# A change to a kernel

A Trainium2 kernel in raw Bass. Each change is traced through the code before it is run; then its result is given, and at the end why.

## The inputs

From the reference program:

~~~python
kernel_name = 'mk_hybrid_d2_jaxref_r8_68a1e7'
~~~

The reference program's inputs, by name, type and shape:

~~~text
L0_attn_a_x: float32 [2, 512, 256]
L0_attn_a_Wq: float32 [256, 2048]
L0_attn_a_Wk: float32 [256, 2048]
L0_attn_a_Wv: float32 [256, 2048]
L0_attn_a_Wo: float32 [2048, 256]
L0_attn_a_betas: float32 [1, 16, 1, 128]
L0_attn_b_Wq: float32 [256, 2048]
L0_attn_b_bq: float32 [2048]
L0_attn_b_Wk: float32 [256, 2048]
L0_attn_b_bk: float32 [2048]
L0_attn_b_Wv: float32 [256, 2048]
L0_attn_b_bv: float32 [2048]
L0_attn_b_Wo: float32 [2048, 256]
L0_attn_b_bo: float32 [256]
L0_ffn_gate_w: float32 [8, 256]
L0_ffn_shared_gate_w: float32 [1, 256]
L0_ffn_shared_gate_up_w: float32 [1408, 256]
L0_ffn_shared_down_w: float32 [256, 704]
L0_ffn_w13: float32 [8, 352, 256]
L0_ffn_w2: float32 [8, 256, 176]
L1_attn_a_Wq: float32 [256, 256]
L1_attn_a_bq: float32 [256]
L1_attn_a_Wk: float32 [64, 256]
L1_attn_a_bk: float32 [64]
L1_attn_a_Wv: float32 [64, 256]
L1_attn_a_bv: float32 [64]
L1_attn_a_Wo: float32 [256, 256]
L1_attn_a_bo: float32 [256]
L1_attn_b_Wq: float32 [256, 256]
L1_attn_b_Wk: float32 [256, 64]
L1_attn_b_Wv: float32 [256, 64]
L1_attn_b_Wout: float32 [256, 256]
L1_ffn_gate_w: float32 [8, 256]
L1_ffn_w1: float32 [8, 256, 352]
L1_ffn_w2: float32 [8, 176, 256]
L1_ffn_sw1: float32 [176, 256]
L1_ffn_sw2: float32 [176, 256]
L1_ffn_sw3: float32 [256, 176]
~~~

## The kernel

This version passes the check below. Parts that the changes do not touch are left out, as marked.

~~~python
from contextlib import ExitStack
import concourse.bass as bass
from concourse import mybir
ALU = mybir.AluOpType
ACT = mybir.ActivationFunctionType
AX = mybir.AxisListType
F32 = mybir.dt.float32
F32R = mybir.dt.float32r
BF16 = mybir.dt.bfloat16
U32 = mybir.dt.uint32
I32 = mybir.dt.int32
P = 128
B, S, D = 2, 512, 256
TOK = B * S
NT = TOK // P
TB = S // P
DC = D // P
HALF = 512
NHALF = TOK // HALF
LN_EPS = 1e-5
NEG = -1e30
N_EXP, TOP_K, INTER = 8, 2, 176
# ... lines 23 to 25 left out
TILES = (TOK * TOP_K + N_EXP * (P - 1)) // P
SH_GATE, SH_UP, SH_DOWN = 0, DC * P, 2 * DC * P
# ... lines 28 to 30 left out
ROWS = TOP_K * NT
XG_RING, Y_RING = 8, 8
E_PART = EXP_COLS // 2
AT_ORDER = P
AT_OWNER = AT_ORDER + 2 * N_EXP * N_EXP
AT_SLOT = AT_OWNER + TILES * N_EXP
AT_TILE = AT_SLOT + P
AT_BLOCK = AT_TILE + TILES
AT_PART = AT_BLOCK + ROWS
TABLE_COLS = AT_PART + 1 + TILES
def f32(ap):
    return ap.bitcast(F32)
def spread(ap, n):
    return ap.unsqueeze(len(ap.shape)).broadcast_to([*ap.shape, n])
# ... lines 45 to 48 left out
        self.engine, self.sem, self.n = engine, sem, 0
# ... lines 50 to 58 left out
def keep_busy(pe, res, bank, n):
    for _ in range(n):
        pe.matmul(bank, res.zeros[:, 0:P], res.zeros[:], start=True, stop=True, skip_group_check=True)
# ... lines 62 to 77 left out
        self.res = res
# ... lines 79 to 95 left out
    def root(self, pool, half, ready=False):
        at = slice(half * TB, (half + 1) * TB)
# ... lines 98 to 105 left out
class Norm:
    def __init__(self, nc, ctx, sem, name, res, banks, xn=None, by_segment=False, measured="",
                 by_run=False):
        sb = lambda what, shape: ctx.enter_context(nc.sbuf_tensor(f"{name}_{what}", shape, F32))
        self.res, self.banks, self.by_segment, self.measured, self.by_run = res, banks, by_segment, measured, by_run
# ... lines 111 to 123 left out
    def normalise(self, dve):
        x, res = self.res.x, self.res
        for h in range(NHALF):
# ... lines 127 to 130 left out
            for t in range(h * TB, (h + 1) * TB):
                dve.tensor_scalar(self.xn[:, t, :], x[:, t, :], res.moments[:, t, 0:1], res.rstd[:, t:t + 1],
                                  ALU.subtract, ALU.mult).then_inc(self.normed, 1)
# ... lines 134 to 173 left out
    def high_part(self, act, k):
        act.wait_ge(self.turned, k + 1)
        act.activation(self.half_of(self.res.xh, k), self.turned_half(k), ACT.Copy).then_inc(self.hi_done, 1)
# ... lines 177 to 179 left out
def ffn_stage(nc, name, res, shared, experts, gate_w, routing, scratch, owner_is_gated, renormalise, measured, out, held_hi=None):
    n_shared = shared.shape[0]
    early = n_shared > 2
    n_first = n_shared - 2 if early else 1
    x_rows, y_rows = scratch
    with ExitStack() as ctx:
        sem = ctx.enter_context(Semaphores(nc, name))
        sb = lambda what, shape, dt=F32: ctx.enter_context(nc.sbuf_tensor(f"{name}_{what}", shape, dt))
# ... lines 188 to 190 left out
        banks = [ctx.enter_context(nc.psum_tensor(f"{name}_bank{i}", [P, HALF], F32)) for i in range(8)]
        acc, gate_bank, up_bank = banks[:4], (banks[4], banks[6]), (banks[5], banks[7])
        logit_bank, token_bank, rank_bank, list_bank = banks[0:2], banks[2], banks[3], banks[0]
        xt_bank, u_bank, ht_bank, y_bank = (banks[4], banks[7]), banks[5:7], banks[0:2], banks[2:4]
        norm = Norm(nc, ctx, sem, f"{name}_ln", res, [b[:] for b in banks[4:8]], measured=measured)
# ... lines 196 to 203 left out
        order = tables[:, AT_ORDER:AT_OWNER].rearrange("p (a e f) -> p a e f", a=2, e=N_EXP)
        tile_of_expert = tables[:, AT_OWNER:AT_SLOT].rearrange("p (i e) -> p i e", e=N_EXP)
        tile_iota = tables[:, AT_TILE:AT_BLOCK]
        block_id, partition = tables[:, AT_BLOCK:AT_PART], tables[:, AT_PART:AT_PART + 1]
        spare_row = tables[:, AT_PART + 1:AT_PART + 1 + TILES]
        earlier, ones, slot_iota = (sb(what, [P, P], BF16) for what in ("earlier", "ones", "slot_iota"))
# ... lines 210 to 244 stand in the diff
        tables_loaded, earlier_made = sem("tables_loaded"), sem("earlier_made")
        gate_loaded, gate_hi_done, gate_split = sem("gate_loaded"), sem("gate_hi_done"), sem("gate_split")
# ... lines 247 to 252 stand in the diff
        silu_done, h_done, h_hi_done, h_lo_done = sem("silu_done"), sem("h_done"), sem("h_hi_done"), sem("h_lo_done")
        acc_ready, acc_read, y_added = sem("acc_ready"), sem("acc_read"), sem("y_added")
        diagonal_done, second_added = sem("diagonal_done"), sem("second_added")
        by_vector = TOP_K if early else 1
# ... lines 257 to 265 left out
        at_once = min(3, n_shared)
        parts = n_shared - at_once + 1
        def final(engine, n):
            engine.wait_ge(acc_read, (4 if early else 0) + n + 1)
        def rows_of(n):
            return slice(P // 2, P) if n == n_shared - 1 else slice(0, P)
# ... lines 272 to 276 left out
        def _(sp):
            sp.dma_start(gate_raw[:], gate_w).then_inc(gate_loaded, 16)
            for n in range(n_shared):
                if n >= 3:
                    sp.wait_ge(raw_lo_done, n - 2)
# ... lines 282 to 302 left out
        def _(pool):
# ... lines 304 to 315 left out
            def scatter(i):
                pool.wait_ge(y_done, i + 1)
# ... lines 318 to 323 stand in the diff
                gather(i)
            for i in range(TILES):
# ... lines 326 to 329 left out
        def _(pe):
            def fill(bank, column, n, half):
                at = slice(half * HALF, (half + 1) * HALF)
                for c in range(DC):
                    w = slice(column + c * P, column + (c + 1) * P)
                    last = product(pe, bank[:], (w_hi[:, n % 3, w], w_lo[:, n % 3, w]),
                                   (res.xh[:, c, at], res.xl[:, c, at]), c == 0, c == DC - 1)
                return last
            def up(n, half):
                pe.wait_ge(raw_lo_done, n + 1)
                if n:
                    pe.wait_ge(silu_done, 2 * n + half - 1)
                if n == n_shared - 1:
                    pe.wait_ge(h_done, 2 * n + half - 1)
                fill(gate_bank[half], SH_GATE, n, half).then_inc(gate_ready, 1)
                if n == n_shared - 1:
                    return
# ... lines 347 to 352 stand in the diff
                    if n == 0 and early and t == 0:
                        pe.wait_ge(rows_known, 1)
                        clear_acc(acc[0:1])
                    at = slice(t * P, (t + 1) * P)
                    k = rows_of(n)
                    last = product(pe, acc[t // 2][:, t % 2 * D:(t % 2 + 1) * D],
                                   (h_hi[k, n % 2, at], h_lo[k, n % 2, at]),
# ... lines 360 to 367 left out
            def rank():
                pe.wait_ge(hits_done, 1)
                pe.matmul(rank_bank[:, 0:NT * N_EXP], earlier[:], hits[:].rearrange("p t e -> p (t e)"),
                          start=True, stop=False, skip_group_check=True)
                for t in range(NT):
                    later = NT - t
                    last = pe.matmul(rank_bank[:, (t + 1) * N_EXP:(NT + 1) * N_EXP], ones[:],
                                     hits[:, t:t + 1, :].broadcast_to([P, later, N_EXP]),
# ... lines 376 to 381 stand in the diff
                        last = pe.matmul(list_bank[:, 0:3 * TILES], slot_hit[:, j, :],
                                         tile_hit[:, j, :, :].rearrange("p a i -> p (a i)"),
                                         start=j == 0, stop=j == ROWS - 1, skip_group_check=True)
                last.then_inc(listed, 1)
            keep_busy(pe, res, rank_bank[:], 6 if measured == "moments" else 1)
            norm.tensor(pe)
            keep_busy(pe, res, rank_bank[:], 3)
# ... lines 389 to 403 left out
            up(0, 0)
            rank()
            up(0, 1)
            if early:
# ... lines 408 to 417 stand in the diff
                for n in range(2, n_first):
                    up(n, 0)
                    up(n, 1)
                    down(n - 1, False)
                down(n_first - 1, True)
            def turn_x(i):
                pe.wait_ge(xg_loaded[i % XG_RING], 16 * (i // XG_RING) + 16)
                if i < 2:
                    pe.wait_ge(h_done, 2 * n_first)
# ... lines 427 to 430 left out
            def expert_up(i):
                pe.wait_ge(xe_lo_done, i + 1)
                if i < 2:
                    pe.wait_ge(h_done, 2 * n_first)
# ... lines 435 to 441 left out
                last.then_inc(u_ready, 1)
            def turn_h(i):
# ... lines 444 to 449 stand in the diff
                last.then_inc(ht_ready, 1)
            def expert_down(i):
                pe.wait_ge(he_lo_done, i + 1)
                if i < 2 and early:
# ... lines 454 to 461 left out
            def find_owners(i):
                some = min(4, TILES - i)
# ... lines 464 to 483 left out
            for i in range(TILES):
# ... lines 485 to 488 left out
                expert_down(i)
                if i + 3 < TILES:
# ... lines 491 to 498 stand in the diff
            if not early:
                down(0, False)
            for n in range(n_first + 1, n_shared):
                up(n, 0)
                up(n, 1)
                down(n - 1, False)
# ... lines 505 to 511 stand in the diff
                        last = pe.matmul(acc[n][:, t % 2 * D:(t % 2 + 1) * D], weight_diagonal[:, t, :], yg[:, 1, t, :],
                                         start=False, stop=True, skip_group_check=True)
                    last.then_inc(second_added, 1)
            if out is None:
                keep_busy(pe, res, up_bank[0][:], 18 if early else 11)
        @block.scalar
        def _(act):
            def high(n):
                if n >= 3:
                    act.wait_ge(w_used, n - 2)
                act.wait_ge(raw_loaded[n % 3], 16 * (n // 3) + 16)
                act.activation(halves(n)[0], raw[:, n % 3, :], ACT.Copy).then_inc(raw_hi_done, 1)
            act.wait_ge(gate_loaded, 16)
# ... lines 525 to 536 stand in the diff
                act.activation(gate_exp[:], logits[:, :, N_EXP], ACT.Exp, scale=-1.0).then_inc(exp_done, 1)
            def shared_run(some):
                for n in some:
                    for half in range(NHALF):
# ... lines 541 to 557 stand in the diff
                    act.wait_ge(u_ready, i - 1)
                act.activation(xe_hi[:, i % 2, :], xt_bank[i % 2][:, 0:D], ACT.Copy).then_inc(xe_hi_done, 1)
            def silu_of(i):
# ... lines 561 to 563 left out
                act.activation(silu_e[:, i % 2, :], u_bank[i % 2][:, 0:INTER], ACT.Silu).then_inc(silu_e_done, 1)
            def h_out(i):
# ... lines 566 to 568 left out
                act.activation(he_hi[0:IHALF, i % 2, :], ht_bank[i % 2][0:IHALF, 0:D], ACT.Copy).then_inc(he_hi_done, 1)
            def y_out(i):
# ... lines 571 to 573 left out
                act.activation(y[:, i % Y_RING, :], y_bank[i % 2][:, 0:D], ACT.Copy).then_inc(y_done, 1)
# ... lines 575 to 581 left out
            for i in range(TILES):
                if i + 2 < TILES:
                    silu_of(i + 2)
                if i + 4 < TILES:
                    x_out(i + 4)
# ... lines 587 to 593 stand in the diff
            def low(n):
                hi, lo = halves(n)
                dve.wait_ge(raw_hi_done, n + 1)
                dve.tensor_tensor(lo, raw[:, n % 3, :], f32(hi), ALU.subtract).then_inc(raw_lo_done, 1)
            def h_of(n, half):
# ... lines 599 to 615 stand in the diff
            dve.wait_ge(gate_hi_done, 1)
            dve.tensor_tensor(gate_lo[:], gate_raw[:], f32(gate_hi[:]), ALU.subtract).then_inc(gate_split, 1)
# ... lines 618 to 623 stand in the diff
            dve.wait_ge(earlier_made, 3)
            dve.wait_ge(logits_back, 1)
            then(dve.tensor_copy(logits[:], token_bank[:, 0:NT * 16].rearrange("p (t g) -> p t g", g=16)[:, :, 0:GATES]))
            for t in range(NT):
                last = dve.max(top8[:, t, :], logits[:, t, 0:N_EXP])
            then(last)
# ... lines 630 to 638 stand in the diff
            if early:
                for n in range(1, at_once):
                    low(n)
            if early:
# ... lines 643 to 671 stand in the diff
            dve.wait_ge(listed, 1)
            found = list_bank[:, 0:3 * TILES].rearrange("p (a i) -> p a i", a=3)
            dve.scalar_tensor_tensor(spare[:], found[:, 2, :], 1.0, spare_row, ALU.subtract, ALU.mult).then_inc(spare_done, 1)
            then(dve.tensor_scalar(row[:], found[:, 0, :], float(P), float(ROWS * P), ALU.mult, ALU.add))
            then(dve.tensor_tensor(row[:], row[:], found[:, 1, :], ALU.add))
            dve.wait_ge(spare_done, 1)
            then(dve.tensor_tensor(to_row[:], row[:], spare[:], ALU.subtract))
            dve.tensor_scalar(from_row[:], to_row[:], TOK - 1, None, ALU.bitwise_and).then_inc(rows_known, 1)
            if not early:
                h_of(0, 0)
                h_of(0, 1)
            then(dve.tensor_reduce(upto[:], before[:, 1, :, :], AX.X, ALU.add))
            then(dve.tensor_tensor(passed[:], tile_of_expert, upto[:].unsqueeze(1).broadcast_to([P, TILES, N_EXP]),
                                   ALU.is_ge))
            then(dve.tensor_reduce(owner_f[:], passed[:], AX.X, ALU.add))
            dve.tensor_scalar(owner[:], owner_f[:], float(N_EXP - 1), None, ALU.min).then_inc(owner_done, 1)
# ... lines 688 to 694 stand in the diff
                        h_of(n, half)
                    for half in range(NHALF):
                        h_low(n, half)
                    if 1 <= n and n + 2 < n_shared:
                        low(n + 2)
            def add_shared(b, run):
                ends = n_shared if run == 2 or not early else n_first
# ... lines 702 to 717 left out
            def add_tiles(n):
                dve.wait_ge(y_back[n], 16 * TOP_K)
                if early:
                    dve.wait_ge(acc_read, n + 1)
                for k in range(by_vector):
                    for t in (2 * n, 2 * n + 1):
                        if k:
                            dve.wait_ge(y_added, 2 * by_vector * n + 2 * (k - 1) + t % 2 + 1)
                        dve.scalar_tensor_tensor(res.x[:, t, :], yg[:, k, t, :], token_w[:, t, k:k + 1], res.x[:, t, :],
                                                 ALU.mult, ALU.add).then_inc(y_added, 1)
            def measure(n):
                if out is None:
                    final(dve, n)
                    for t in (2 * n, 2 * n + 1):
# ... lines 732 to 756 stand in the diff
            def h_of_tile(i):
                dve.wait_ge(silu_e_done, i + 1)
                if i >= 2:
                    dve.wait_ge(ht_ready, i - 1)
                dve.tensor_tensor(h_e[:, i % 2, :], u_bank[i % 2][:, INTER:2 * INTER], silu_e[:, i % 2, :],
                                  ALU.mult).then_inc(h_e_done, 1)
# ... lines 763 to 783 left out
            for i in range(TILES):
                if i + 2 < TILES:
                    h_of_tile(i + 2)
                if i + 4 < TILES:
# ... lines 788 to 797 stand in the diff
            add_tiles(1)
            if early:
                h_of(n_shared - 1, 1)
                for half in range(NHALF):
                    h_low(n_shared - 1, half)
# ... lines 803 to 810 left out
HEADS, DH = 16, 128
# ... lines 812 to 817 left out
def wide_stage(nc, name, res, t, by_run):
    scale = 1.0 / DH ** 0.5
    with ExitStack() as ctx:
        sem = ctx.enter_context(Semaphores(nc, name))
        sb = lambda what, shape, dt=F32: ctx.enter_context(nc.sbuf_tensor(f"{name}_{what}", shape, dt))
        banks = [ctx.enter_context(nc.psum_tensor(f"{name}_bank{i}", [P, HALF], F32)) for i in range(8)]
# ... lines 824 to 829 left out
        probs = scratch[:].rearrange("p (u r) n -> p u r n", u=2)
# ... lines 831 to 838 left out
        neg_max, row_sum = sb("neg_max", [P, 4 * GROUP]), sb("row_sum", [P, 4 * GROUP])
# ... lines 840 to 851 left out
        scores_ready, max_done, exp_done, inverse_done, probs_done = (
            sem("scores_ready"), sem("max_done"), sem("exp_done"), sem("inverse_done"), sem("probs_done"))
# ... lines 854 to 874 left out
        def fills_of_step(i, b, h, more):
# ... lines 876 to 879 left out
            mine = [(i + b, 1 - b, kind, f) for kind, f in fills[n * h:n * (h + 1)]]
# ... lines 881 to 922 left out
        def _(pool):
# ... lines 924 to 945 left out
            pool.tensor_tensor(res.x[:], res.x[:], bo[:].unsqueeze(1).broadcast_to([P, NT, D]), ALU.add).then_inc(bo_added, 1)
# ... lines 947 to 960 left out
        def _(pe):
# ... lines 962 to 968 left out
            def fill(i, b, kind, f, bank):
                both = lambda c, at: (res.xh[:, c, at], res.xl[:, c, at])
                if kind == "k":
                    if f == 0:
                        pe.wait_ge(w_split[0], i + 1)
                    for c in range(DC):
                        last = product(pe, bank[:], weights(0, c, f * DH, DH), both(c, slice(b * S, (b + 1) * S)),
                                       c == 0, c == DC - 1)
                    last.then_inc(k_ready, 1)
                if kind == "q":
                    for j in range(2):
                        sub = slice((2 * f + j) * DH, (2 * f + j + 1) * DH)
                        for c in range(DC):
                            both_batches = tuple(x[:, c, :].rearrange("p (b n) -> p b n", b=B)[:, :, bass.ds(i * P, P)]
                                                 for x in (res.xh, res.xl))
                            last = product(pe, bank[:, j * B * P:(j + 1) * B * P], (wq_hi[:, c, sub], wq_lo[:, c, sub]),
                                           both_batches, j == 0 and c == 0, c == DC - 1)
                    last.then_inc(q_ready, 1)
                if kind == "v":
                    if f == 0:
                        pe.wait_ge(w_split[1], i + 1)
                    for c in range(DC):
                        last = product(pe, bank[:], both(c, slice(b * S + f * P, b * S + (f + 1) * P)),
                                       weights(1, c, 0, WIDE), c == 0, c == DC - 1)
                    last.then_inc(v_ready, 1)
# ... lines 994 to 1006 left out
            def scores(b, h, n, u):
                if u == 2:
                    pe.wait_ge(exp_done, 4 * n + 2)
# ... lines 1010 to 1039 left out
            def unit(i, b, more):
                U = B * i + b
                for h in range(GROUP):
# ... lines 1043 to 1052 left out
                    if follows:
                        pe.wait_ge(exp_done, 4 * n + 3)
# ... lines 1055 to 1058 left out
                    if follows:
                        pe.wait_ge(exp_done, 4 * n + 4)
# ... lines 1061 to 1097 left out
        def _(act):
            def high_q(a):
                act.wait_ge(wq_loaded[a], 16)
                act.activation(wq_hi[:, :, q_half(a)], wq_raw[:, :, q_half(a)], ACT.Copy).then_inc(wq_hi_done, 1)
# ... lines 1102 to 1104 left out
            act.activation(w_hi[:, 0, :], w_raw[:, 0, :], ACT.Copy).then_inc(k_hi_done, 1)
# ... lines 1106 to 1111 left out
            def exponentials(h, n, u):
                for r in UNIT_ROWS[u]:
                    act.wait_ge(max_done, 4 * n + max(r, 1) + 1)
                    act.activation(probs[:, h % 2, r, 0:(r + 1) * P], score_bank(h, r), ACT.Exp,
                                   bias=neg_max[:, 4 * h + r:4 * h + r + 1],
                                   accum_out=row_sum[:, 4 * h + r:4 * h + r + 1]).then_inc(exp_done, 1)
# ... lines 1118 to 1123 left out
            def unit(i, b, more):
                U = B * i + b
                for h in range(GROUP):
# ... lines 1127 to 1144 left out
                    act.activation(o_hi[:], o_bank[:], ACT.Copy).then_inc(o_hi_done, 1)
# ... lines 1146 to 1159 left out
        def _(dve):
# ... lines 1161 to 1175 left out
            dve.tensor_scalar(bq[:], bq[:], scale, None, ALU.mult).then_inc(bq_scaled, 1)
# ... lines 1177 to 1197 left out
            def normalise(h, n, u):
                for r in UNIT_ROWS[u]:
                    one = row_sum[:, 4 * h + r:4 * h + r + 1]
                    dve.wait_ge(exp_done, 4 * n + r + 1)
                    dve.reciprocal(one, one).then_inc(inverse_done, 1)
                    dve.wait_ge(inverse_done, 4 * n + r + 1)
                    mine = probs[:, h % 2, r, 0:(r + 1) * P]
                    dve.tensor_scalar(mine, mine, one, None, ALU.mult).then_inc(probs_done, 1)
# ... lines 1206 to 1255 left out
def causal_gqa_stage(nc, name, res, t, held_hi):
    RING = 4
    with ExitStack() as ctx:
        sem = ctx.enter_context(Semaphores(nc, name))
        sb = lambda what, shape, dt=F32: ctx.enter_context(nc.sbuf_tensor(f"{name}_{what}", shape, dt))
        pairs = [ctx.enter_context(nc.psum_tensor(f"{name}_pair{i}", [P, 2, HALF], F32)) for i in range(RING)]
        norm = Norm(nc, ctx, sem, f"{name}_ln", res, [pairs[k // 2][:, k % 2, :] for k in range(NHALF * DC)], measured="first")
# ... lines 1263 to 1271 left out
        ident, pick = sb("ident_r", [P, P], F32R), sb("pick", [P, P], F32R)
# ... lines 1273 to 1293 left out
        scores_ready, exp_done = sem("scores_ready"), sem("exp_done")
# ... lines 1295 to 1307 left out
        def ring_order():
            both = lambda kind, U, n, some=(0, 1): [(kind, U, n, h) for h in some]
            order = [("norm", 0), ("norm", 1), ("keys", 0), ("q", 0), ("values", 0)]
# ... lines 1311 to 1632 left out
        def _(dve):
# ... lines 1634 to 1697 left out
            def add_to_stream(n):
                b = OUTS[n][0] // PER_KV
                mine = res.x[:, b * TB:(b + 1) * TB, :]
# ... lines 1701 to 1769 left out
def rms_gqa_stage(nc, name, res, t):
    with ExitStack() as ctx:
        sem = ctx.enter_context(Semaphores(nc, name))
        sb = lambda what, shape, dt=F32: ctx.enter_context(nc.sbuf_tensor(f"{name}_{what}", shape, dt))
        banks = [ctx.enter_context(nc.psum_tensor(f"{name}_bank{i}", [P, HALF], F32)) for i in range(8)]
# ... lines 1775 to 1808 left out
        scores_ready, exp_done, o_ready, o_copied, sum_spread, inverse_done, o_done = (
# ... lines 1810 to 1853 left out
        def _(pe):
# ... lines 1855 to 1863 left out
            def fill(m):
                b, f = fills[m]
                release(ring(m))
                if m < 2:
                    pe.wait_ge(norm.lo_done, norm.ready(0))
                    pe.wait_ge(*((kv_split, 1) if m == 0 else (wq_split, 1)))
                if 2 <= m < 4:
                    pe.wait_ge(norm.lo_done, m + 1)
                if m == FILLS:
                    pe.wait_ge(norm.lo_done, norm.ready(1))
                for c in range(DC):
                    at = slice(c * P, (c + 1) * P)
                    w = pair(w_hi, w_lo, f, at) if f < PER_KV else pair(kv_hi, kv_lo, slice((2 * c + 1) * P, (2 * c + 2) * P))
                    last = product(pe, s_bank[ring(m) % 4][:], w, pair(res.xh, res.xl, c, batch(b)), c == 0, c == DC - 1)
                last.then_inc(fill_ready, 1)
# ... lines 1879 to 2018 left out
        def _(act):
# ... lines 2020 to 2045 left out
            for s in range(TB * UNITS):
# ... lines 2047 to 2052 left out
                for g in range(KV_HEADS):
                    act.wait_ge(scores_ready, 4 * s + g + 1)
                    act.activation(exps[:, s % 2, g, :], s_bank[g][:], ACT.Exp,
                                   scale=rms[:, b, 1, j:j + 1]).then_inc(exp_done, 1)
# ... lines 2057 to 2170 left out
SEG = 64
PAIRS = S // (2 * SEG)
SEGS = S // SEG
# ... lines 2174 to 2178 left out
def recurrent_stage(nc, name, res, t):
    scale = 1.0 / DH ** 0.5
    with ExitStack() as ctx:
        sem = ctx.enter_context(Semaphores(nc, name))
        sb = lambda what, shape, dt=F32: ctx.enter_context(nc.sbuf_tensor(f"{name}_{what}", shape, dt))
# ... lines 2184 to 2209 left out
        probs, probs_t = sb("probs", [P, 2, SEGS, SEG]), sb("probs_t", [P, PAIRS, P])
        neg_max, row_sum = sb("neg_max", [P, 2, SEGS]), sb("row_sum", [P, 2, SEGS])
# ... lines 2212 to 2225 left out
        scores_ready, max_done, exp_done, sum_inverse, probs_done = (
# ... lines 2227 to 2232 left out
        JOBS = [("v", 0), ("v", 1), ("q", 0), ("q", 1)]
# ... lines 2234 to 2324 left out
        def _(pe):
# ... lines 2326 to 2333 left out
            def fill(m, slot, bank, ready):
                h, half = divmod(m, 2)
                for c in range(DC):
                    w = slice(c * WIDE + h * DH, c * WIDE + (h + 1) * DH)
                    last = product(pe, bank[:], (w_hi[:, slot, w], w_lo[:, slot, w]),
                                   (res.xh[:, c, half_at(half)], res.xl[:, c, half_at(half)]), c == 0, c == DC - 1)
                last.then_inc(ready, 1)
# ... lines 2341 to 2358 left out
            def job(G, x, first):
                if x >= 4:
                    before, n = JOBS[x - 4]
# ... lines 2362 to 2507 left out
        def _(act):
# ... lines 2509 to 2517 left out
            def read_queries(G, seg, u):
                act.wait_ge(inverse_done, step(G, seg, u))
                for h in range(2):
                    last = act.activation(natural[:, seg, 2 * u + h, :], retrieved[u][:, 1, h, 0:DH], ACT.Copy,
                                          scale=inverse[:, u, 1, h:h + 1])
# ... lines 2523 to 2535 left out
            def dot_part(G, h):
                act.wait_ge(dot_ready, signals(GROUP * G + h + 1))
                for b in range(B):
                    last = act.activation(segments(dot[:])[:, SEGS * h:SEGS * (h + 1), b, :],
                                          work[2 + b][:].rearrange("p (s n) -> p s n", n=SEG), ACT.Copy,
                                          scale=rest_gate[:, G * GROUP + h:G * GROUP + h + 1])
# ... lines 2542 to 2612 left out
        def _(dve):
# ... lines 2614 to 2643 left out
            def deltas(G, seg, u):
                last_one = seg == SEGS - 1
                dve.wait_ge(retrieved_ready, step(G, seg, u))
                some = slice(1, 2) if last_one else slice(0, 2)
# ... lines 2648 to 2656 left out
            def remember(G, seg, u):
                mine = memory[:].rearrange("p (b h) n -> p b h n", b=B)[:, :, 2 * u:2 * u + 2, :]
# ... lines 2659 to 2752 left out
        sb = lambda what, dt: ctx.enter_context(nc.sbuf_tensor(f"{name}_{what}", [P, columns], dt))
        self.res, self.experts, self.parts, self.columns = res, experts, parts, columns
# ... lines 2755 to 2757 left out
    def piece(self, pool, n, expert, at, first=False):
# ... lines 2759 to 2774 left out
        sb = lambda what, shape, dt=F32: ctx.enter_context(nc.sbuf_tensor(what, shape, dt))
        self.x = sb("x", [P, NT, D])
        self.xh, self.xl = sb("xn_t_hi", [P, DC, TOK], F32R), sb("xn_t_lo", [P, DC, TOK], F32R)
        self.ident, self.by_token = sb("ident", [P, P]), sb("by_token", [P, P])
# ... lines 2779 to 2813 left out
def build_program(nc, t, out, stages=STAGES):
    with ExitStack() as ctx:
        res = Residual(nc, ctx)
        t = {**t, "x_mid": nc.dram_tensor("x_mid", (SEG, SEGS // 2, 2, B, D), F32, kind="Internal").ap()}
        for n in range(2):
            t[f"experts{n}_parts"] = [nc.dram_tensor(f"experts{n}_{part}", (N_EXP, P, EXP_COLS), F32, kind="Internal").ap()
# ... lines 2820 to 2847 left out
        at = slice(k * P, min((k + 1) * P, len(gate)))
# ... lines 2849 to 2866 left out
    at = 0
# ... lines 2868 to 2871 left out
def routing_layout(np):
    experts, some = np.arange(N_EXP), np.arange(P)
# ... lines 2874 to 2876 left out
    tiles = np.repeat(np.arange(TILES), N_EXP)
    row = np.concatenate([base.ravel(), upto.ravel(), tiles, some, np.arange(TILES),
                          np.arange(ROWS) - ROWS]).astype(np.float32)
    partition = some[:, None].astype(np.float32)
# ... lines 2881 to 2947 left out
    half = HD // 2
# ... lines 2949 to 2969 left out
~~~

## The check

Each version is built for the chip and then run in the instruction-level simulator with its race detector on. The run must end, and the outputs must be finite and agree with the reference within bounds. A version can fail by a data race, a semaphore race, a deadlock, NaN or inf, wrong values, a read of memory that it has not written, or a refusal by the build. The simulator fills memory that was never written with NaN and refuses most reads of bytes that still belong to an earlier tile.

## Change 1, to the kernel above

~~~diff
--- before.py
+++ after.py
@@ -210,35 +210,38 @@
         gate_raw = sb("gate_raw", [P, DC, P])
         gate_hi, gate_lo = sb("gate_hi", [P, DC, P], F32R), sb("gate_lo", [P, DC, P], F32R)
         logits_t = first_of("logits_t", [P, TOK])
+        silu, h_full = sb("silu", [P, NHALF, HALF]), sb("h_full", [P, NHALF, HALF])
+        weight_diagonal = None if early else sb("weight_diagonal", [P, NT, P])
+        assert early or n_shared == 2
+        silu_last, h_last = (silu, h_full) if early else (sb("silu_last", [P, NHALF, HALF]), weight_diagonal[:].rearrange("p (a t) q -> p a (t q)", a=NHALF))
+        last_bank = gate_bank if early else (banks[2], banks[1])
+        silu_of_chunk = lambda n: silu_last if n == n_shared - 1 else silu
+        h_of_chunk = lambda n: h_last if n == n_shared - 1 else h_full
         xe_hi, xe_lo = sb("xe_hi", [P, 2, D], F32R), sb("xe_lo", [P, 2, D], F32R)
         logits, shifted = sb("logits", [P, NT, GATES]), sb("shifted", [P, NT, N_EXP])
         probs, row_sum = sb("probs", [P, NT, N_EXP]), sb("row_sum", [P, NT])
         gate_exp = sb("gate_exp", [P, NT])
         top8, at8 = sb("top8", [P, NT, 8]), sb("at8", [P, NT, 8], U32)
-        at_f = sb("at_f", [P, NT, TOP_K])
         hit = sb("hit", [P, TOP_K, NT, N_EXP])
         hits = sb("hits", [P, NT, N_EXP], BF16)
         token_w, chosen = sb("token_w", [P, NT, TOP_K]), sb("chosen", [P, NT, TOP_K])
         full = sb("full", [P, N_EXP], I32)
-        tiles = sb("tiles", [P, N_EXP])
         before = sb("before", [P, 2, N_EXP, N_EXP])
         base, upto = sb("base", [P, N_EXP]), sb("upto", [P, N_EXP])
         slot, mine = sb("slot", [P, NT, N_EXP]), sb("mine", [P, TOP_K, NT, N_EXP])
         position = sb("position", [P, ROWS])
-        in_tile_int, in_tile, in_slot = sb("in_tile_int", [P, ROWS], I32), sb("in_tile", [P, ROWS]), sb("in_slot", [P, ROWS], BF16)
+        in_tile, in_slot = sb("in_tile", [P, ROWS], I32), sb("in_slot", [P, ROWS])
         slot_hit = sb("slot_hit", [P, ROWS, P], BF16)
         tile_hit = sb("tile_hit", [P, ROWS, 3, TILES], BF16)
         row, spare = sb("row", [P, TILES]), sb("spare", [P, TILES])
         to_row, from_row = sb("to_row", [P, TILES], I32), sb("from_row", [P, TILES], I32)
         passed, owner_f = sb("passed", [P, TILES, N_EXP]), sb("owner_f", [P, TILES])
         owner = sb("owner", [P, TILES], I32)
-        silu, h_full = sb("silu", [P, NHALF, HALF]), sb("h_full", [P, NHALF, HALF])
         h_hi, h_lo = sb("h_hi", [P, 2, TOK], F32R), sb("h_lo", [P, 2, TOK], F32R)
         yg = first_of("yg", [P, TOP_K, NT, D])
         xg, y = sb("xg", [P, XG_RING, D]), sb("y", [P, Y_RING, D])
         silu_e, h_e = sb("silu_e", [P, 2, INTER]), sb("h_e", [P, 2, INTER])
         he_hi, he_lo = sb("he_hi", [P, 2, 2 * P], F32R), sb("he_lo", [P, 2, 2 * P], F32R)
-        weight_diagonal = None if early else sb("weight_diagonal", [P, NT, P])
         raw_loaded = [sem(f"raw_loaded{i}") for i in range(3)]
         raw_hi_done, raw_lo_done = sem("raw_hi_done"), sem("raw_lo_done")
         w_used = sem("w_used")
@@ -247,6 +250,7 @@
         logits_ready, logits_copied, logits_back = sem("logits_ready"), sem("logits_copied"), sem("logits_back")
         shifted_done, exp_done, step = sem("shifted_done"), sem("exp_done"), sem("vector_step")
         hits_done, ranked, slot_hit_done, listed = sem("hits_done"), sem("ranked"), sem("slot_hit_done"), sem("listed")
+        tile_hit_done, blocks_done, lanes_done = sem("tile_hit_done"), sem("blocks_done"), sem("lanes_done")
         rows_known, owner_done, spare_done = sem("rows_known"), sem("owner_done"), sem("spare_done")
         x_stored = sem("x_stored")
         gate_ready, up_ready = sem("gate_ready"), sem("up_ready")
@@ -318,6 +322,8 @@
                 pool.indirect_dma_start(
                     out=y_rows[:, :], out_offset=bass.IndirectOffsetOnAxis(ap=to_row[:, i:i + 1].bitcast(U32), axis=0),
                     in_=y[:, i % Y_RING, :], in_offset=None).then_inc(y_stored[i % Y_RING], 16)
+            pool.wait_ge(tile_hit_done, 1)
+            pool.tensor_tensor(tile_hit[:, :, 0, :], tile_hit[:, :, 2, :], spread(block_id, TILES), ALU.mult).then_inc(blocks_done, 1)
             pool.wait_ge(x_stored, 16 * NHALF)
             pool.wait_ge(rows_known, 1)
             for i in range(XG_RING):
@@ -347,6 +353,9 @@
                 if n:
                     pe.wait_ge(h_done, 2 * n + half - 1)
                 fill(up_bank[half], SH_UP, n, half).then_inc(up_ready, 1)
+            def up_last(half):
+                pe.wait_ge(raw_lo_done, n_shared)
+                fill(last_bank[half], SH_GATE, n_shared - 1, half).then_inc(gate_ready, 1)
             def down(n, last_of_run, order=range(NT)):
                 for t in order:
                     pe.wait_ge(h_lo_done, 2 * n + t // TB + 1)
@@ -376,6 +385,8 @@
                                      start=False, stop=t == NT - 1, skip_group_check=True)
                 last.then_inc(ranked, 1)
             def list_rows():
+                pe.wait_ge(blocks_done, 1)
+                pe.wait_ge(lanes_done, 1)
                 for h in range(2):
                     pe.wait_ge(slot_hit_done, h + 1)
                     for j in range(h * ROWS // 2, (h + 1) * ROWS // 2):
@@ -408,10 +419,11 @@
                 up(1, 0)
                 up(1, 1)
             else:
-                keep_busy(pe, res, banks[1][:], 9)
+                up_last(0)
             list_rows()
             if not early:
-                keep_busy(pe, res, banks[1][:], 20)
+                up_last(1)
+                keep_busy(pe, res, banks[3][:], 12)
             if early:
                 clear_acc(acc[1:])
                 down(0, False, (2, 3, 4, 5, 6, 7, 0, 1))
@@ -444,6 +456,8 @@
                 pe.wait_ge(h_e_done, i + 1)
                 if i < 2 and early:
                     pe.wait_ge(acc_read, i + 1)
+                elif i == 1:
+                    pe.wait_ge(h_done, 2 * n_shared)
                 for c in range(2):
                     last = pe.transpose(ht_bank[i % 2][0:IHALF, c * P:(c + 1) * P],
                                         h_e[:, i % 2, c * IHALF:(c + 1) * IHALF], res.ident[:])
@@ -491,8 +505,9 @@
                     expert_up(i + 3)
             pe.wait_ge(xe_lo_done, TILES)
             pe.wait_ge(h_e_done, TILES)
-            up(n_first, 0)
-            up(n_first, 1)
+            if early:
+                up(n_first, 0)
+                up(n_first, 1)
             pe.wait_ge(he_lo_done, TILES)
             pe.wait_ge(y_done, TILES)
             clear_acc()
@@ -505,7 +520,7 @@
             keep_busy(pe, res, up_bank[0][:], 3 if early else 0)
             down(n_shared - 1, early)
             if not early:
-                pe.wait_ge(diagonal_done, 1)
+                pe.wait_ge(diagonal_done, 2)
                 for n in range(NT // 2):
                     pe.wait_ge(y_back[n], 16 * TOP_K)
                     for t in (2 * n, 2 * n + 1):
@@ -525,12 +540,15 @@
             act.activation(gate_hi[:], gate_raw[:], ACT.Copy).then_inc(gate_hi_done, 1)
             norm.scalar(act)
             high(0)
+            if not early:
+                high(1)
             for half in range(NHALF):
                 act.wait_ge(logits_ready, half + 1)
                 act.activation(logits_t[:, half * HALF:(half + 1) * HALF], logit_bank[half][:],
                                ACT.Copy).then_inc(logits_copied, 1)
-            for n in range(1, at_once):
-                high(n)
+            if early:
+                for n in range(1, at_once):
+                    high(n)
             act.wait_ge(shifted_done, 1)
             act.activation(probs[:], shifted[:], ACT.Exp).then_inc(exp_done, 1)
             if owner_is_gated:
@@ -541,17 +559,38 @@
                         act.wait_ge(gate_ready, 2 * n + half + 1)
                         if n:
                             act.wait_ge(h_done, 2 * n + half - 1)
-                        act.activation(silu[rows_of(n), half, :], gate_bank[half][0:P // 2, :] if n == n_shared - 1 else gate_bank[half][:],
+                        act.activation(silu_of_chunk(n)[rows_of(n), half, :], last_bank[half][0:P // 2, :] if n == n_shared - 1 else gate_bank[half][:],
                                        ACT.Silu).then_inc(silu_done, 1)
                     if n >= 2:
                         act.wait_ge(w_used, n - 1)
                     for half in range(NHALF):
                         act.wait_ge(h_done, 2 * n + half + 1)
-                        act.activation(h_hi[rows_of(n), n % 2, half * HALF:(half + 1) * HALF], h_full[rows_of(n), half, :],
+                        act.activation(h_hi[rows_of(n), n % 2, half * HALF:(half + 1) * HALF], h_of_chunk(n)[rows_of(n), half, :],
                                        ACT.Copy).then_inc(h_hi_done, 1)
                     if 1 <= n and n + 2 < n_shared:
                         high(n + 2)
-            shared_run(range(n_first))
+            def silu_half(n, half):
+                act.wait_ge(gate_ready, 2 * n + half + 1)
+                act.activation(silu_of_chunk(n)[rows_of(n), half, :], last_bank[half][0:P // 2, :] if n == n_shared - 1 else gate_bank[half][:],
+                               ACT.Silu).then_inc(silu_done, 1)
+            def high_half(n, half):
+                act.wait_ge(h_done, 2 * n + half + 1)
+                act.activation(h_hi[rows_of(n), n % 2, half * HALF:(half + 1) * HALF], h_of_chunk(n)[rows_of(n), half, :],
+                               ACT.Copy).then_inc(h_hi_done, 1)
+            def mark_lanes():
+                act.wait_ge(tile_hit_done, 1)
+                act.activation(tile_hit[:, :, 1, :], tile_hit[:, :, 2, :], ACT.Copy, scale=partition).then_inc(lanes_done, 1)
+            if early:
+                mark_lanes()
+                shared_run(range(n_first))
+            else:
+                silu_half(0, 0)
+                silu_half(0, 1)
+                mark_lanes()
+                silu_half(1, 0)
+                silu_half(1, 1)
+                high_half(0, 0)
+                high_half(0, 1)
             def x_out(i):
                 act.wait_ge(xt_ready, i + 1)
                 if i >= 2:
@@ -587,7 +626,10 @@
                 if i + 1 < TILES:
                     h_out(i + 1)
                 y_out(i)
-            shared_run(range(n_first, n_shared))
+                if not early and i in (2, 3):
+                    high_half(1, i - 2)
+            if early:
+                shared_run(range(n_first, n_shared))
         @block.vector
         def _(dve):
             then = Chain(dve, step)
@@ -599,17 +641,17 @@
                 dve.wait_ge(silu_done, 2 * n + half + 1)
                 if n < n_shared - 1:
                     dve.wait_ge(up_ready, 2 * n + half + 1)
-                if n:
+                if n and early:
                     dve.wait_ge(h_hi_done, 2 * n + half - 1)
                     dve.wait_ge(h_lo_done, 2 * n + half - 1)
-                k, up_rows = rows_of(n), (gate_bank if n == n_shared - 1 else up_bank)[half]
-                dve.tensor_tensor(h_full[k, half, :], up_rows[k, :], silu[k, half, :], ALU.mult).then_inc(h_done, 1)
+                k, up_rows = rows_of(n), (last_bank if n == n_shared - 1 else up_bank)[half]
+                dve.tensor_tensor(h_of_chunk(n)[k, half, :], up_rows[k, :], silu_of_chunk(n)[k, half, :], ALU.mult).then_inc(h_done, 1)
             def h_low(n, half):
                 at = slice(half * HALF, (half + 1) * HALF)
                 dve.wait_ge(h_hi_done, 2 * n + half + 1)
                 dve.wait_ge(h_done, 2 * n + half + 1)
                 k = rows_of(n)
-                dve.tensor_tensor(h_lo[k, n % 2, at], h_full[k, half, :], f32(h_hi[k, n % 2, at]),
+                dve.tensor_tensor(h_lo[k, n % 2, at], h_of_chunk(n)[k, half, :], f32(h_hi[k, n % 2, at]),
                                   ALU.subtract).then_inc(h_lo_done, 1)
             norm.statistics(dve)
             norm.normalise(dve)
@@ -618,6 +660,8 @@
             norm.low_parts(dve)
             dve.memset(ones[:], 1.0).then_inc(earlier_made, 1)
             low(0)
+            if not early:
+                low(1)
             dve.wait_ge(tables_loaded, 16)
             dve.tensor_copy(earlier[:], tables[:, 0:P]).then_inc(earlier_made, 1)
             dve.tensor_copy(slot_iota[:], tables[:, AT_SLOT:AT_TILE]).then_inc(earlier_made, 1)
@@ -630,9 +674,8 @@
             for t in range(NT):
                 last = dve.max_index(at8[:, t, :], top8[:, t, :], logits[:, t, 0:N_EXP])
             then(last)
-            then(dve.tensor_copy(at_f[:], at8[:, :, 0:TOP_K]))
             then(dve.tensor_tensor(hit[:].rearrange("p k t e -> p t k e"), res.iota[:].unsqueeze(2).broadcast_to([P, NT, TOP_K, N_EXP]),
-                                   spread(at_f[:], N_EXP), ALU.is_equal))
+                                   spread(at8[:, :, 0:TOP_K], N_EXP), ALU.is_equal))
             dve.tensor_tensor(hits[:], hit[:, 0, :, :], hit[:, 1, :, :], ALU.add).then_inc(hits_done, 1)
             dve.tensor_tensor(shifted[:], logits[:, :, 0:N_EXP], top8[:, :, 0:1].broadcast_to([P, NT, N_EXP]),
                               ALU.subtract).then_inc(shifted_done, 1)
@@ -643,29 +686,23 @@
                 h_of(0, 0)
                 h_of(0, 1)
             dve.wait_ge(ranked, 1)
-            then(dve.tensor_scalar(full[:], rank_bank[:, NT * N_EXP:(NT + 1) * N_EXP], float(P - 1), None,
-                                   ALU.add))
-            then(dve.tensor_scalar(full[:], full[:], 7, None, ALU.logical_shift_right))
-            then(dve.tensor_copy(tiles[:], full[:]))
-            then(dve.tensor_tensor(before[:], order, tiles[:].unsqueeze(1).unsqueeze(1).broadcast_to([P, 2, N_EXP, N_EXP]),
+            then(dve.tensor_scalar(full[:], rank_bank[:, NT * N_EXP:(NT + 1) * N_EXP], (P - 1) / 2, 1.0 / P,
+                                   ALU.add, ALU.mult))
+            then(dve.tensor_tensor(before[:], order, full[:].unsqueeze(1).unsqueeze(1).broadcast_to([P, 2, N_EXP, N_EXP]),
                                    ALU.mult))
             then(dve.tensor_reduce(base[:], before[:, 0, :, :], AX.X, ALU.add))
             then(dve.tensor_tensor(slot[:], rank_bank[:, 0:NT * N_EXP].rearrange("p (t e) -> p t e", e=N_EXP),
                                    base[:].unsqueeze(1).broadcast_to([P, NT, N_EXP]), ALU.add))
             then(dve.tensor_tensor(mine[:], hit[:], slot[:].unsqueeze(1).broadcast_to([P, TOP_K, NT, N_EXP]), ALU.mult))
             then(dve.tensor_reduce(position[:].rearrange("p (k t) -> p k t", k=TOP_K), mine[:], AX.X, ALU.add))
-            then(dve.tensor_copy(in_tile_int[:], position[:]))
-            then(dve.tensor_scalar(in_tile_int[:], in_tile_int[:], 7, None, ALU.logical_shift_right))
-            then(dve.tensor_copy(in_tile[:], in_tile_int[:]))
-            dve.scalar_tensor_tensor(in_slot[:], in_tile[:], -float(P), position[:], ALU.mult, ALU.add)
-            then(dve.tensor_tensor(tile_hit[:, :, 2, :], tile_iota.unsqueeze(1).broadcast_to([P, ROWS, TILES]),
-                                   spread(in_tile[:], TILES), ALU.is_equal))
-            dve.tensor_tensor(tile_hit[:, :, 0, :], tile_hit[:, :, 2, :], spread(block_id, TILES), ALU.mult)
-            then(dve.tensor_scalar(tile_hit[:, :, 1, :], tile_hit[:, :, 2, :], partition, None, ALU.mult))
+            then(dve.tensor_scalar(in_tile[:], position[:], -(P - 1) / 2, 1.0 / P, ALU.add, ALU.mult))
+            dve.tensor_tensor(tile_hit[:, :, 2, :], tile_iota.unsqueeze(1).broadcast_to([P, ROWS, TILES]),
+                              spread(in_tile[:], TILES), ALU.is_equal).then_inc(tile_hit_done, 1)
+            then(dve.scalar_tensor_tensor(in_slot[:], in_tile[:], -float(P), position[:], ALU.mult, ALU.add))
             for h in range(2):
-                some = slice(h * ROWS // 2, (h + 1) * ROWS // 2)
-                dve.tensor_tensor(slot_hit[:, some, :], slot_iota[:].unsqueeze(1).broadcast_to([P, ROWS // 2, P]),
-                                  spread(in_slot[:, some], P), ALU.is_equal).then_inc(slot_hit_done, 1)
+                for j in range(h * ROWS // 2, (h + 1) * ROWS // 2):
+                    last = dve.tensor_scalar(slot_hit[:, j, :], slot_iota[:], in_slot[:, j:j + 1], None, ALU.is_equal)
+                last.then_inc(slot_hit_done, 1)
             if early:
                 h_low(0, 0)
                 h_low(0, 1)
@@ -688,7 +725,8 @@
             if not early:
                 h_low(0, 0)
                 h_low(0, 1)
-                low(1)
+                h_of(1, 0)
+                h_of(1, 1)
             def shared_run(some):
                 for n in some:
                     for half in range(NHALF):
@@ -732,25 +770,33 @@
                         following.stats(dve, t)
                     if n == 1:
                         following.moments(dve, 0)
-            shared_run(range(1, n_first))
-            dve.wait_ge(exp_done, 2 if owner_is_gated else 1)
-            then(dve.tensor_reduce(row_sum[:], probs[:], AX.X, ALU.add))
-            then(dve.reciprocal(row_sum[:], row_sum[:]))
-            then(dve.tensor_tensor(probs[:], probs[:], spread(row_sum[:], N_EXP), ALU.mult))
-            for k in range(TOP_K):
-                last = dve.tensor_tensor(mine[:, k, :, :], hit[:, k, :, :], probs[:], ALU.mult)
-            then(last)
-            then(dve.tensor_reduce(chosen[:].rearrange("p t k -> p k t"), mine[:], AX.X, ALU.add))
-            if renormalise:
-                then(dve.tensor_tensor(row_sum[:], chosen[:, :, 0], chosen[:, :, 1], ALU.add))
-                then(dve.tensor_scalar(row_sum[:], row_sum[:], 1e-20, None, ALU.add))
+            def softmax():
+                dve.wait_ge(exp_done, 2 if owner_is_gated else 1)
+                then(dve.tensor_reduce(row_sum[:], probs[:], AX.X, ALU.add))
                 then(dve.reciprocal(row_sum[:], row_sum[:]))
-                then(dve.tensor_tensor(token_w[:], chosen[:], spread(row_sum[:], TOP_K), ALU.mult))
-            else:
-                then(dve.tensor_copy(token_w[:], chosen[:]))
-            if not early:
-                dve.tensor_tensor(weight_diagonal[:], res.ident[:].unsqueeze(1).broadcast_to([P, NT, P]), spread(token_w[:, :, 1], P),
+                then(dve.tensor_tensor(probs[:], probs[:], spread(row_sum[:], N_EXP), ALU.mult))
+            def choose():
+                for k in range(TOP_K):
+                    last = dve.tensor_tensor(mine[:, k, :, :], hit[:, k, :, :], probs[:], ALU.mult)
+                then(last)
+                then(dve.tensor_reduce(chosen[:].rearrange("p t k -> p k t"), mine[:], AX.X, ALU.add))
+            def weigh():
+                if renormalise:
+                    then(dve.tensor_tensor(row_sum[:], chosen[:, :, 0], chosen[:, :, 1], ALU.add))
+                    then(dve.tensor_scalar(row_sum[:], row_sum[:], 1e-20, None, ALU.add))
+                    then(dve.reciprocal(row_sum[:], row_sum[:]))
+                    then(dve.tensor_tensor(token_w[:], chosen[:], spread(row_sum[:], TOP_K), ALU.mult))
+                else:
+                    then(dve.tensor_copy(token_w[:], chosen[:]))
+            def diagonal(half):
+                some = slice(half * TB, (half + 1) * TB)
+                dve.tensor_tensor(weight_diagonal[:, some, :], res.ident[:].unsqueeze(1).broadcast_to([P, TB, P]), spread(token_w[:, some, 1], P),
                                   ALU.mult).then_inc(diagonal_done, 1)
+            if early:
+                shared_run(range(1, n_first))
+                softmax()
+                choose()
+                weigh()
             if owner_is_gated:
                 then(dve.tensor_scalar(gate_exp[:], gate_exp[:], 1.0, None, ALU.add))
                 then(dve.reciprocal(gate_exp[:], gate_exp[:]))
@@ -788,10 +834,21 @@
                     low_x(i + 4)
                 if i + 1 < TILES:
                     low_h(i + 1)
-            for half in range(NHALF):
-                h_of(n_first, half)
-            for half in range(NHALF):
-                h_low(n_first, half)
+                if not early and i in (4, 5):
+                    h_low(1, i - 4)
+                if not early and i == 7:
+                    softmax()
+                if not early and i == 8:
+                    choose()
+                if not early and i == 9:
+                    weigh()
+                if not early and i in (11, 12):
+                    diagonal(i - 11)
+            if early:
+                for half in range(NHALF):
+                    h_of(n_first, half)
+                for half in range(NHALF):
+                    h_low(n_first, half)
             add_tiles(0)
             if early:
                 h_of(n_shared - 1, 0)
~~~

### Trace

1. The hunks, in order.
- Allocations: `silu`, `h_full` and `weight_diagonal` move up. `silu_last` is new. `h_last` aliases `weight_diagonal` when not early. `last_bank` is `(banks[2], banks[1])` when not early. `at_f`, `tiles` and `in_tile_int` go; `in_tile` becomes I32, `in_slot` F32.
- New semaphores: `tile_hit_done`, `blocks_done`, `lanes_done`.
- Pool writes `tile_hit[:, :, 0, :]`.
- PE: `up_last` is new; `list_rows` gains two waits; not early, `up_last(0/1)` surround `list_rows`; `keep_busy` moves to `banks[3]`; `turn_h(1)` waits on `h_done`; the late `up(n_first, ·)` is early only; `diagonal_done` goes to 2.
- ACT: `high(1)` comes earlier; `silu_half`, `high_half` and `mark_lanes` (plane 1 of `tile_hit`) are new.
- DVE: `h_of` drops two waits when not early; `low(1)` comes earlier; `at8` is used directly; the shifts become rounded multiplies; `slot_hit` is written row by row; softmax, weights and diagonal move into the tile loop.

2. Numbers. `TILES = (2048 + 8·127) // 128 = 3064 // 128 = 23`, `ROWS = 16`, `NT = 8`, `TB = 4`. Not early: `n_shared = 2`, `n_first = 1`, `at_once = 2`. `h_last` has 2 × (4·128) = 2 × 512 columns, the shape of `h_full`. Loop indices 2 to 12 lie below 23.

3. `banks[2]` is `token_bank` and now `last_bank[0]`. Does `up_last(0)` overwrite logits that DVE still reads? `rank()` precedes it on PE and waits `hits_done >= 1`. DVE increments `hits_done` after `then(dve.tensor_copy(logits[:], token_bank...))`. `Chain` is left out; it is constructed on the `step` semaphore. That wait closes the suspicion.

4. `banks[1]` is `logit_bank[1]` and `last_bank[1]`. ACT's copy increments `logits_copied`; the lines that produce `logits_back` are left out. The old `keep_busy(banks[1], 9)` wrote this bank even earlier than `up_last(1)` now does, and `logits_back` precedes `hits_done` on DVE. No new exposure arises here.

5. `keep_busy(banks[3], 12)` writes `rank_bank`. The last DVE read is `then(slot = rank_bank + base)`, ahead of `in_tile`, `tile_hit_done` and `slot_hit_done`. `list_rows` waits on those before `keep_busy` is issued, so the read has finished.

6. Later PE writers of `banks[1]` and `banks[2]`. `ht_bank[1] = banks[1]`: `turn_h(1)` waits `h_done >= 4`, and `h_of(1,1)` is the fourth increment, after `silu_done >= 4`. `y_bank[0] = banks[2]`: `expert_down(0)` waits `he_lo_done >= 1`, incremented by DVE in the tile section, and the left-out `low_h` depends on `ht_ready`. On PE `turn_h(1)` may come after `expert_down(0)`, but `turn_h(0)` waits `h_e_done >= 1`. That increment belongs to a DVE instruction behind `h_of(1,0)`. The Trainium skill, "PSUM — Partial Sum Buffer", states that the VectorE queue is strict FIFO, so a later DVE completion covers that earlier read. Most of `find_owners` is left out.

7. ACT and DVE on one `last_bank`: ACT reads partitions 0:64, DVE 64:128 after `silu_done >= 2n+half+1`. They are ordered and lie in different quadrants.

8. Counts, not early. `gate_ready`: up(0,0)=1, up(0,1)=2, up_last=3,4; `silu_half` waits 1,2,3,4. `h_done`: h_of(0,0),(0,1),(1,0),(1,1) give 1 to 4. `h_hi_done`: high_half (0,0),(0,1) give 1,2; (1,0),(1,1) at i = 2,3 give 3,4. `h_low` waits 1,2 and, at i = 4,5, 3,4. `raw_lo_done` reaches 2 at the early `low(1)`, which waits `raw_hi_done >= 2` from the early `high(1)`. Each semaphore has one incrementing engine.

9. Deadlock, not early. ACT: exp, silu(0,0), silu(0,1), `mark_lanes`, silu(1,·), high_half(0,·). PE: up(0,0), rank, up(0,1), up_last(0), list_rows. Of the printed waits, the up fills for n = 0 need no DVE result but `raw_lo_done` and `hits_done`. DVE reaches `tile_hit_done` needing only `ranked`. `list_rows` then gets `lanes_done` and `blocks_done`. DVE after `listed`: h_of(0,·) needs silu 1,2; h_low(0,·) needs high_half(0,·), behind silu(1,1), which needs up_last(1), issued straight after `list_rows`. h_of(1,·) needs silu 3,4. Pool does its multiply before `rows_known`; its earlier lines are left out. No cycle shows.

10. Deadlock, early. ACT runs `mark_lanes()` before `shared_run(range(n_first))`. DVE order:
`if early: h_of(0, 0); h_of(0, 1)`, then `dve.wait_ge(ranked, 1)`, then the chain to `tile_hit_done`.
The hunk context shows `h_of(0, 0)` and `h_of(0, 1)` indented under the `if early:` at line 642, directly above `dve.wait_ge(ranked, 1)`. `h_of(0, 0)` begins `dve.wait_ge(silu_done, 1)`. `silu_done` is first incremented in ACT's `shared_run`, at n = 0, half = 0. ACT reaches it only after `act.wait_ge(tile_hit_done, 1)` in `mark_lanes`. `tile_hit_done` is incremented only by the DVE `is_equal`, which stands after `h_of(0, 0)` in DVE's stream. ACT waits on DVE and DVE waits on ACT: a cycle on every schedule. PE stops too, at `up(1, 0)` on `silu_done >= 1`. The call sites are left out, but `assert early or n_shared == 2`, the two expert sets `experts0`/`experts1` and the many `early` branches indicate stages of each kind.

11. The `h_last` alias. `diagonal` at i = 11,12 overwrites bytes read by high_half(1,·) and h_low(1,·). `h_low` waited `h_hi_done >= 3, 4`, and `then` waits in softmax, choose and weigh lie between. PE waits `diagonal_done >= 2`. The dropped waits in `h_of` guarded reuse of `h_full`, which chunk 1 no longer uses.

12. `tile_hit`: Pool and ACT read plane 2 after `tile_hit_done` and write disjoint planes in SBUF, legal for both. `tables` were loaded before DVE passed `tables_loaded`. The old unsignalled `in_slot` write is now under `then`.

13. Rounding. `full = (c + 63.5)/128`: c = 0 → 0.496, c = 1 → 0.504, c = 128 → 1.496, c = 129 → 1.504. Round-to-nearest gives the ceiling; truncation would not. `in_tile`: p = 0 → −0.496, p = 127 → 0.496, p = 128 → 0.504. The Trainium skill does not say how the fp32 to int32 write rounds. U32 and I32 inputs are converted to fp32, exact at these sizes ("VectorE: DVE Perf Modes").

14. Space: `silu_last` adds 4 KiB per partition in the non-early stage only; the total cannot be formed.

15. Weighing. The cycle of step 10 is certain whenever an early stage runs, and no output exists afterwards for a rounding error to show in. A rounding fault in a non-early stage run beforehand is possible only. The expected first failure is a hang between `mark_lanes` and `h_of(0, 0)`.

Verdict before the run: it deadlocks (chance of passing: 6 in 100).

### Result

The version deadlocked.

~~~text
DeadlockException: Deadlock detected!
simulate(): machine quiescent with 36 timeline(s) still parked — deadlock:
  core 0 I-5239: parked on SemWait { wait: SyncWait { sync_type: semaphore, id: 241, ant_name: Some("s1_y_stored0"), wait_mode: sem_ge_imm, wait_value: Some(48), wait_reg: None }, receive_overhead_ns: 0 }
  core 0 I-5264: parked on SemWait { wait: SyncWait { sync_type: semaphore, id: 202, ant_name: Some("s1_tile_hit_done"), wait_mode: sem_ge_imm, wait_value: Some(1), wait_reg: None }, receive_overhead_ns: 35 }
  core 0 I-5542: parked on SemWait { wait: SyncWait { sync_type: semaphore, id: 211, ant_name: Some("s1_silu_done"), wait_mode: sem_ge_imm, wait_value: Some(1), wait_reg: None }, receive_overhead_ns: 29 }
[cut]
~~~

## Trying a fix

Step 10 found this fault. Of the printed waits, `s1_tile_hit_done` at 1 is that of `mark_lanes` or its Pool twin, and `s1_silu_done` at 1 that of `h_of(0, 0)` or `up(1, 0)`. `s1_y_stored0` at 48, three scatters, is downstream. The message is cut.

~~~diff
--- before.py
+++ after.py
@@ -582,6 +582,7 @@
                 act.activation(tile_hit[:, :, 1, :], tile_hit[:, :, 2, :], ACT.Copy, scale=partition).then_inc(lanes_done, 1)
             if early:
+                shared_run(range(1))
                 mark_lanes()
-                shared_run(range(n_first))
+                shared_run(range(1, n_first))
             else:
                 silu_half(0, 0)
~~~

Chunk 0 on ACT now needs only `gate_ready` and `h_done` up to 2, which DVE gives before `ranked`. DVE then reaches `tile_hit_done`, and `lanes_done` follows before `list_rows` needs it. Of `silu_done` and `h_done`, `up(1, 0)` and `up(1, 1)` need chunk 0 only, so no new cycle shows. No count or allocation changes. The remaining risk is a second fault that the hang hid: the rounding to int32 in `full` and `in_tile`, or a race resting on left-out lines. Chance of passing: 82 in 100.

The patched version passed the check.

The pass confirms that the cycle is gone and that no second fault lay behind it in the simulator; the patched version was not run on a chip. The patch cures the fault. `mark_lanes()` now also stands behind chunk 0's two `h_hi` copies, which the cure does not need. Between the Silu activations and those copies is another place, as the branch without `early` has it; that place was not tried on the early branch. That `s1_y_stored0` is downstream rests on a left-out wait.

## Why change 1 failed

The rule comes from the code: a wait holds the rest of its engine's stream, so an increment that the other engine needs before it can end that wait must not stand behind it. Before the change VectorE wrote plane 1 of `tile_hit` itself, after `h_of(0, 0)` in its own stream, and ScalarE reached `shared_run` without waiting for that. A chip would hang too, since no schedule meets these waits (not run); the Trainium skill, "Debugging Trainium Hangs", names unsatisfiable semaphore waits as a cause of hangs.

The trace in hindsight. Step 10 decided it, with the right cycle. The call sites are left out, so it inferred from other lines that an early stage runs; the pass of a patch that touches only the early branch settles that. Steps 3, 4, 6, 9 and 11 rested in part on left-out lines (`Chain`, `logits_back`, `find_owners`, Pool's opening lines). Step 13's doubt over rounding on the int32 write, raised again in step 15, concerns lines that the patched version keeps unchanged; its pass settles that doubt for the simulator only, and on the chip it is not run.

To carry over. When work moves to another engine behind a new wait, list on each branch (`early` and not) the increments that now stand after that wait in the engine's stream, and check that the producer of the new semaphore waits on none of them first, directly or through another engine.
